# A change to a kernel

A Trainium2 kernel in raw Bass. Each change is traced through the code before it is run; then its result is given, and at the end why.

## The inputs

From the reference program:

~~~python
kernel_name = 'mk_prb_d1_jaxref_r4_b363d1'
_drawn_inputs = setup_inputs
def setup_inputs(seed: int=0):
    np.random.seed(seed)
    _w = jnp.asarray
    def _L0_attn_setup():
        import jax, jax.numpy as jnp
        import numpy as np
        BSZ, L, D, N = (2, 512, 256, 16)
        key = jax.random.key(seed)
        ks = jax.random.split(key, 6)
        x = jax.random.normal(ks[0], (BSZ, L, D), dtype=jnp.float32)
        A = -0.5 - 0.5 * jax.random.uniform(ks[1], (D, N), dtype=jnp.float32)
        s = 1.0 / np.sqrt(D)
        W_delta = jax.random.normal(ks[2], (D, D), dtype=jnp.float32) * s
        delta_bias = jnp.zeros((D,), dtype=jnp.float32)
        W_B = jax.random.normal(ks[3], (D * N, D), dtype=jnp.float32) * s
        W_C = jax.random.normal(ks[4], (D * N, D), dtype=jnp.float32) * s
        return {'x': x, 'A': A, 'W_delta': W_delta, 'delta_bias': delta_bias, 'W_B': W_B, 'W_C': W_C}
    _L0_attn_in = _L0_attn_setup()
    def _L0_ffn_setup():
        import jax, jax.numpy as jnp
        import numpy as np
        E = 8
        K = 2
        D = 256
        P = 1024
        key = jax.random.key(seed)
        ks = jax.random.split(key, 8)
        s = lambda fan_in: 1.0 / np.sqrt(fan_in)
        x = jax.random.normal(ks[0], (2, 512, D), dtype=jnp.float32)
        W1 = jax.random.normal(ks[1], (E, D, P), dtype=jnp.float32) * s(D)
        b1 = jax.random.normal(ks[2], (E, P), dtype=jnp.float32) * 0.01
        W2 = jax.random.normal(ks[3], (E, P, D), dtype=jnp.float32) * s(P)
        b2 = jax.random.normal(ks[4], (E, D), dtype=jnp.float32) * 0.01
        Wr = jax.random.normal(ks[5], (D, E), dtype=jnp.float32) * s(D)
        br = jax.random.normal(ks[6], (E,), dtype=jnp.float32) * 0.01
        return {'x': x, 'W1': W1, 'b1': b1, 'W2': W2, 'b2': b2, 'Wr': Wr, 'br': br}
    _L0_ffn_in = _L0_ffn_setup()
    _d = {'L0_attn_x': _L0_attn_in['x'], 'L0_attn_A': _L0_attn_in['A'], 'L0_attn_W_delta': _L0_attn_in['W_delta'], 'L0_attn_delta_bias': _L0_attn_in['delta_bias'], 'L0_attn_W_B': _L0_attn_in['W_B'], 'L0_attn_W_C': _L0_attn_in['W_C'], 'L0_ffn_W1': _L0_ffn_in['W1'], 'L0_ffn_b1': _L0_ffn_in['b1'], 'L0_ffn_W2': _L0_ffn_in['W2'], 'L0_ffn_b2': _L0_ffn_in['b2'], 'L0_ffn_Wr': _L0_ffn_in['Wr'], 'L0_ffn_br': _L0_ffn_in['br']}
    _x0 = _d['L0_attn_x']
    _d['L0_attn_x'] = jax.random.normal(jax.random.fold_in(jax.random.key(seed), 1), (2, 2048, 256), dtype=_x0.dtype)
    del _x0
    return _d
def setup_inputs(seed=0):
    import zlib
    import numpy as np
    out = dict(_drawn_inputs(seed))
    spreads = {'L0_attn_delta_bias': (0.0, 0.1)}
    factors = {'L0_ffn_b1': 38.052, 'L0_ffn_b2': 25.632, 'L0_ffn_br': 5.714}
    for name, (base, spread) in spreads.items():
        noise = np.random.default_rng([zlib.crc32(name.encode()), seed]).standard_normal(out[name].shape)
        drawn = base * np.exp(spread * noise) if base else spread * noise
        out[name] = jnp.asarray(drawn.astype(out[name].dtype))
    for name, factor in factors.items():
        out[name] = (out[name] * factor).astype(out[name].dtype)
    return out
~~~

## The kernel

This version passes the check below. Parts that the changes do not touch are left out, as marked.

~~~python
from contextlib import ExitStack
import concourse.bass as bass
import concourse.mybir as mybir
from concourse.alu_op_type import AluOpType as ALU
F32 = mybir.dt.float32
F16 = mybir.dt.float16
I32 = mybir.dt.int32
U32 = mybir.dt.uint32
ACT = mybir.ActivationFunctionType
AX = mybir.AxisListType
P = 128
B, L, D = 2, 2048, 256
T = B * L
N = 16
E = 8
F = 1024
KC = D // P
FC = F // P
NT = T // P
CH = 512
CT = CH // P
NCH = T // CH
RCH = L // CH
EPS = 1e-5
WSCALE = 64.0
BT = 256
BS = BT // P
NBLK = 2 * T // BT + E - 1
NSLOT = NBLK * BT
MAXB = T // BT
BIG = 3.0e38
TILES = KC * N
PIECE = 1024
NPIECE = 4
class Chain:
    def __init__(self, eng, sem):
        self.eng, self.sem, self.n = eng, sem, 0
# ... lines 38 to 51 left out
def softplus_parts(nc, act, keep, src, z_ready, z_count, chain, chain_at, taken, ln_done):
# ... lines 53 to 59 left out
    act.wait_ge(chain, chain_at + KC)
    nc.scalar.activation(keep["zt"][:], keep["zt"][:], ACT.Exp, scale=-1.0).then_inc(chain, 1)
    act.wait_ge(chain, chain_at + (KC + 1))
    nc.scalar.activation(keep["zt"][:], keep["zt"][:], ACT.Ln, bias=1.0).then_inc(ln_done, 1)
def prologue(nc, io, keep, banks, ctx):
    def sb(name, shape, dt):
        return ctx.enter_context(nc.sbuf_tensor(name, shape, dt))
    def sem(name):
        return ctx.enter_context(nc.semaphore(name))
    GN = 2
    GW = GN * D
    NG = N // GN
    stB, stC = (keep["yall"][:, m:m + 2].rearrange("p a b c -> p (a b c)").rearrange(
        "p (r c m) -> p r c m", r=2, c=KC) for m in (0, 2))
    xall = keep["xall"]
    xcur = sb("xcur", [P, 2, CT, D], F32)
# ... lines 76 to 86 left out
    ones = sb("ones", [P, P], F16)
    tri = sb("tri", [P, P], F16)
    rev = sb("rev", [P, E], F32)
    thr = sb("thr", [P, MAXB], F32)
    blk = sb("blk", [P, NBLK], F32)
    one_r = sb("one_r", [P, NT * E], F32)
    zero = keep["yall"][:, NCH - 1, 0, 0:D]
    rel, zt, dcur = keep["rel"], keep["zt"], keep["dcur"]
    small_in = sem("small_in")
    wgrp_in = [sem("wgrp_in0"), sem("wgrp_in1")]
    x_in = [sem("x_in0"), sem("x_in1")]
    consts = sem("consts")
    zero_set = sem("zero_set")
    b_hi = sem("b_hi")
    b_lo = sem("b_lo")
    c_hi = sem("c_hi")
    c_lo = sem("c_lo")
    wd_hi = sem("wd_hi")
    wd_lo = sem("wd_lo")
    stat_chain = sem("stat_chain")
    act_chain = sem("act_chain")
    var_ready = sem("var_ready")
    std_ready = sem("std_ready")
    xn_ready = sem("xn_ready")
    xn_kept = sem("xn_kept")
    xt_ready = sem("xt_ready")
    xt_hi = sem("xt_hi")
    xt_lo = sem("xt_lo")
    gap_ready = sem("gap_ready")
    gap_exp = sem("gap_exp")
    cnt_ready = sem("cnt_ready")
    cnt_sum = sem("cnt_sum")
    sc_ready = sem("sc_ready")
    z_ready = sem("z_ready")
    z_chain = sem("z_chain")
    ln_ready = sem("ln_ready")
    delta_ready = sem("delta_ready")
    wb_v = io["WBT"].rearrange("(c p) m -> p c m", p=P)
    wc_v = io["WCT"].rearrange("(c p) m -> p c m", p=P)
    x_v = io["x"].rearrange("b (i p) d -> p b i d", p=P)
    WB = keep["WB"][:].rearrange("p h c n d -> p h c (n d)")
    WC = keep["WC"][:].rearrange("p h c n d -> p h c (n d)")
    xT = keep["xT"]
    def router_sb(name):
        return sb(name, [P, NT, E], F32)
    sc, oh1, oh2, tmp = router_sb("sc"), router_sb("oh1"), router_sb("oh2"), router_sb("tmp")
    mx = sb("mx", [P, 2, NT], F32)
    top = sb("top", [P, NT], F32)
    M = sb("M", [P, E, NT], F32)
    cs = sb("cs", [P, E, NT], F32)
    rowc = sb("rowc", [P, E], F16)
    before = sb("before", [P, E], F32)
# ... lines 139 to 144 left out
    ebf = sb("ebf", [P, NBLK], F32)
    def xt_at(part, kc, i, par, lo=0, n=CH):
        return xT[:, bass.ds(i * 2 + par, 1), part, kc, lo:lo + n].squeeze(1)
    block = ctx.enter_context(nc.Block())
    @block.sync
    def _(sp):
        for b in range(B):
            sp.dma_start(xall[:, b * NT // B:(b + 1) * NT // B, :], x_v[:, b, :, :]).then_inc(x_in[b], 16)
        sp.dma_start(stWd[:], io["WdT"].rearrange("(c p) m -> p c m", p=P)).then_inc(small_in, 16)
        sp.dma_start(stWr[:], io["Wr"].rearrange("(c p) m -> p c m", p=P)).then_inc(small_in, 16)
        sp.dma_start(brb[:], io["br"].partition_broadcast(P)).then_inc(small_in, 16)
        sp.dma_start(keep["A"][:], io["A"].rearrange("(h p) n -> p h n", p=P)).then_inc(small_in, 16)
        sp.dma_start(keep["dbias"][:], io["dbias"]).then_inc(small_in, 16)
        with sp.Fori(0, NG // 2) as i:
            for par in range(2):
                sp.wait_ge(b_lo, i * 2 + (par + 1))
                sp.wait_ge(c_lo, i * 2 + (par + 1))
                at = i * (2 * GW) + par * GW
                sp.dma_start(stB[:, par], wb_v[:, :, bass.ds(at, GW)]).then_inc(wgrp_in[par], 16)
                sp.dma_start(stC[:, par], wc_v[:, :, bass.ds(at, GW)]).then_inc(wgrp_in[par], 16)
        sp.wait_ge(zero_set, 1)
        sp.dma_start(io["xs"].rearrange("(p r) d -> p r d", p=P),
                     zero.unsqueeze(1).broadcast_to([P, NSLOT // P, D])).then_inc(keep["zeros_out"], 16)
    @block.gpsimd
    def _(pool):
        pool.sem_inc(c_lo, 2)
        pool.sem_inc(xn_kept, 2)
        nc.gpsimd.memset(zero, 0.0).then_inc(zero_set, 1)
        nc.gpsimd.memset(ident[:], 0.0)
        nc.gpsimd.memset(tri[:], 1.0)
        nc.gpsimd.memset(ones[:], 1.0)
        nc.gpsimd.memset(one_r[:], 1.0).then_inc(consts, 1)
        pool.wait_ge(consts, 1)
        nc.gpsimd.affine_select(out=ident[:], in_=ident[:], compare_op=ALU.not_equal, fill=1.0, base=0,
                                pattern=[[-1, P]], channel_multiplier=1)
        nc.gpsimd.affine_select(out=tri[:], in_=tri[:], compare_op=ALU.is_gt, fill=0.0, base=0,
                                pattern=[[1, P]], channel_multiplier=-1)
        nc.gpsimd.iota(rev[:], pattern=[[-1, E]], base=E, channel_multiplier=0,
                       allow_small_or_imprecise_dtypes=True)
        nc.gpsimd.iota(thr[:], pattern=[[BT, MAXB]], base=0, channel_multiplier=0,
                       allow_small_or_imprecise_dtypes=True)
        nc.gpsimd.iota(blk[:], pattern=[[1, NBLK]], base=0, channel_multiplier=0,
                       allow_small_or_imprecise_dtypes=True).then_inc(consts, 1)
        with pool.Fori(0, NG // 2) as i:
            for par in range(2):
                pool.wait_ge(xn_ready, i * 2 + (par + 1))
                nc.gpsimd.tensor_copy(xall[:, bass.ds(i * (2 * CT) + par * CT, CT), :], xcur[:, par]).then_inc(xn_kept, 1)
                pool.wait_ge(c_hi, i * 2 + (par + 1))
                at = i * (2 * GW) + par * GW
                nc.gpsimd.tensor_tensor(WC[:, 1, :, bass.ds(at, GW)], stC[:, par], WC[:, 0, :, bass.ds(at, GW)],
                                        ALU.subtract).then_inc(c_lo, 1)
        pool.wait_ge(ln_ready, 1)
        nc.gpsimd.tensor_tensor(dcur[:, 0], rel[:, 0], zt[:, 0], ALU.add).then_inc(delta_ready, 1)
        pool.wait_ge(delta_ready, 1)
    @block.scalar
    def _(act):
        act.wait_ge(small_in, 80)
        nc.scalar.activation(stWd[:], stWd[:], ACT.Copy, scale=WSCALE).then_inc(act_chain, 1)
        nc.scalar.activation(stWr[:], stWr[:], ACT.Copy, scale=WSCALE).then_inc(act_chain, 1)
        act.wait_ge(act_chain, 2)
        nc.scalar.activation(Wd[:, 0], stWd[:], ACT.Copy).then_inc(wd_hi, 1)
        nc.scalar.activation(Wr[:, 0], stWr[:], ACT.Copy).then_inc(wd_hi, 1)
        act.wait_ge(var_ready, 1)
        nc.scalar.activation(va[:], vb[:], ACT.Sqrt).then_inc(std_ready, 1)
        def weight_group(i, par):
            at = i * (2 * GW) + par * GW
            act.wait_ge(wgrp_in[par], i * 32 + 32)
            nc.scalar.activation(stC[:, par], stC[:, par], ACT.Copy, scale=WSCALE).then_inc(act_chain, 1)
            nc.scalar.activation(WB[:, 0, :, bass.ds(at, GW)], stB[:, par], ACT.Copy, scale=WSCALE).then_inc(b_hi, 1)
            act.wait_ge(act_chain, i * 2 + (par + 3))
            nc.scalar.activation(WC[:, 0, :, bass.ds(at, GW)], stC[:, par], ACT.Copy).then_inc(c_hi, 1)
        with act.Fori(0, NCH // 2) as i:
            for par in range(2):
                weight_group(i, par)
                for kc in range(KC):
                    act.wait_ge(xt_ready, i * (2 * KC) + ((par + 2) * KC + kc + 1))
                    nc.scalar.activation(xt_at(0, kc, i, par), banks[par * KC + kc][:], ACT.Copy).then_inc(xt_hi, 1)
        softplus_parts(nc, act, keep, banks[4:6], z_ready, 1, z_chain, 0, None, ln_ready)
        act.wait_ge(gap_ready, 1)
        nc.scalar.activation(keep["w"][:, 1, :], keep["w"][:, 0, :], ACT.Exp).then_inc(gap_exp, 1)
    @block.vector
    def _(dve):
        v = nc.vector
        dve.sem_inc(b_lo, 2)
        dve.sem_inc(xt_lo, 2 * KC)
        for b in range(B):
            dve.wait_ge(x_in[b], 16)
            with dve.Fori(b * (NT // B // 4), (b + 1) * (NT // B // 4)) as i:
                for q in range(4):
                    one = bass.ds(i * 4 + q, 1)
                    v.bn_stats(stats[:, one, :].rearrange("p a b -> p (a b)"),
                               xall[:, one, :].rearrange("p a b -> p (a b)")).then_inc(stat_chain, 1)
        ch = Chain(dve, stat_chain)
        ch.n = NT
# ... lines 239 to 258 left out
        with dve.Fori(0, NCH // 2) as i:
            for par in range(2):
                dve.wait_ge(xn_kept, i * 2 + (par + 1))
                dve.wait_ge(xt_ready, i * (2 * KC) + KC * (par + 1))
                for q in range(CT):
                    t = i * (2 * CT) + (par * CT + q)
                    ins = v.tensor_scalar(xcur[:, par, q, :], xall[:, bass.ds(t, 1), :].rearrange("p a b -> p (a b)"),
                                          mean[:, bass.ds(t, 1)], rstd[:, bass.ds(t, 1)],
                                          ALU.subtract, ALU.mult)
                ins.then_inc(xn_ready, 1)
            for par in range(2):
                at = i * (2 * GW) + par * GW
                dve.wait_ge(b_hi, i * 2 + (par + 1))
                v.scalar_tensor_tensor(WB[:, 1, :, bass.ds(at, GW)], stB[:, par], WSCALE, WB[:, 0, :, bass.ds(at, GW)],
                                       ALU.mult, ALU.subtract).then_inc(b_lo, 1)
                for kc in range(KC):
                    dve.wait_ge(xt_hi, i * (2 * KC) + (par * KC + kc + 1))
# ... lines 276 to 298 left out
        last = cs[:, :, NT - 1]
# ... lines 300 to 321 left out
        ch.run(v.tensor_scalar(keep["eblk"][:], ebf[:], float(E - 1), None, ALU.min))
# ... lines 323 to 327 left out
    def _(pe):
        mm = nc.tensor.matmul
        pe.sem_inc(xt_ready, 2 * KC)
        pe.wait_ge(consts, 2)
        pe.wait_ge(wd_lo, 2)
        with pe.Fori(0, NCH // 2) as i:
            for par in range(2):
                pe.wait_ge(xn_ready, i * 2 + par + 1)
                pe.wait_ge(xt_lo, i * (2 * KC) + KC * (par + 1))
                for kc in range(KC):
                    for q in range(CT):
                        ins = nc.tensor.transpose(banks[par * KC + kc][:, q * P:(q + 1) * P],
                                                  xcur[:, par, q, kc * P:(kc + 1) * P], ident[:])
                    ins.then_inc(xt_ready, 1)
            for par in range(2):
                at = i * (2 * CH) + par * CH
                pe.wait_ge(xt_lo, i * (2 * KC) + (par + 3) * KC)
                for q in range(CT):
                    n = 0
                    for kc in range(KC):
                        for a, b in ((0, 0), (0, 1), (1, 0), (1, 1)):
                            n += 1
                            ins = mm(banks[6][:, bass.ds(i * (2 * CT * E) + (par * CT + q) * E, E)],
                                     xt_at(a, kc, i, par, q * P, P), Wr[:, b, kc, :],
                                     start=(n == 1), stop=(n == 4 * KC))
                ins.then_inc(sc_ready, 1)
        project_z(nc, keep, banks[4:6], 0, z_ready)
        pe.wait_ge(cnt_ready, 1)
        mm(banks[7][:, 0:E], tri[:], rowc[:], start=True, stop=True)
        mm(banks[7][:, E:2 * E], ones[:], rowc[:], start=True, stop=True).then_inc(cnt_sum, 1)
def scan_phase(nc, io, keep, banks, ctx, row):
    split_weights, combine = row == 0, row == 1
    def sb(name, shape, dt):
        return ctx.enter_context(nc.sbuf_tensor(f"{name}_{row}", shape, dt))
    def sem(name):
        return ctx.enter_context(nc.semaphore(f"{name}_{row}"))
    AR = 4
# ... lines 365 to 372 left out
    xT, WB, WC, A = keep["xT"], keep["WB"], keep["WC"], keep["A"]
# ... lines 374 to 389 left out
    U_CR, UX_CR, H_CR, HC_CR, ACC_CR, ST_CR, D_CR = 2, 1, AR, 2, 1, AR, 1
    ACCS = TILES - KC
    Z_AT, Z_LOG, D_NEXT, D_HERE = 3, 6, 20, 2
# ... lines 393 to 401 left out
    if combine:
# ... lines 403 to 405 left out
        xres = sb("xres", [P, 2, CT, D], F32)
        ob = sb("ob", [P, 2, CT, D], F32)
        sidx = sb("sidx", [P, 2, 2, CT], U32)
        ycur_done = sem("ycur_done")
        idx_done = sem("idx_done")
        turned = sem("turned")
        gathered = [sem("gathered0"), sem("gathered1")]
        xres_in = [sem("xres_in0"), sem("xres_in1")]
        o_ready = sem("o_ready")
        o_step = sem("o_step")
        o_used = sem("o_used")
        out_sent = [sem("out_sent0"), sem("out_sent1")]
    STEPS = 2 * CT
    def tile(s):
        return s // N, s % N
    def chunk(t, c):
        return t[:, bass.ds(c + row * RCH, 1)].squeeze(1)
    def group_chunk(c, g, last):
        return NCH - 1 if last and g == 0 else c + 3 * g
    def group_at(c, g, last):
        return c * 2 + (1 - g if last else g)
    def group_tiles(c, g, last):
        return bass.ds(group_chunk(c, g, last) * CT, CT)
    def chunks(eng, body):
        if combine:
            with eng.Fori(0, RCH - 1) as c:
                body(c, False)
            body(RCH - 1, True)
        else:
            with eng.Fori(0, RCH) as c:
                body(c, False)
    PIECES = E * NPIECE // RCH
    EPC = E // RCH
    STRIDE = TILES // PIECES
    def store_piece(sp, c, k):
        ex = c * EPC + k // NPIECE
        sp.wait_ge(p_lo, c * PIECES + (k + 1 + 2))
        sp.dma_start(io["wsplit"][bass.ds(ex, 1), :, k % NPIECE, :, :].rearrange("a p h f -> p (a h) f"),
                     whl[:, k % 2]).then_inc(piece_out[k % 2], 16)
    block = ctx.enter_context(nc.Block())
    @block.sync
    def _(sp):
        if split_weights:
            with sp.Fori(0, RCH) as c:
                for k in range(PIECES):
                    par = k % 2
                    ex = c * EPC + k // NPIECE
                    pc = k % NPIECE
                    sp.wait_ge(p_lo, c * PIECES + (k + 1))
                    if pc < KC:
                        src = io["W1"][bass.ds(ex, 1), pc * P:(pc + 1) * P, :].rearrange("a p f -> p (a f)")
                        sp.dma_start(wst[:, par, :], src).then_inc(piece_in[par], 16)
                    else:
                        fc = (pc - KC) * (FC // 2)
                        src = io["W2"][bass.ds(ex, 1), fc * P:(fc + FC // 2) * P, :]\
                            .rearrange("a (c p) d -> p (a c) d", p=P)
                        sp.dma_start(wst[:, par, :].rearrange("p (c d) -> p c d", d=D), src).then_inc(piece_in[par], 16)
                    if k >= 1:
                        store_piece(sp, c, k - 1)
                store_piece(sp, c, PIECES - 1)
            for par in range(2):
                sp.wait_ge(piece_out[par], (RCH * PIECES // 2 + 1) * 16)
        def body(c, last):
            order = (1, 0) if last else (0, 1)
            for g in order:
                sp.wait_ge(o_used, c * 2 + (g + 1))
                sp.dma_start(xres[:, g], io["x_tok"][:, group_tiles(c, g, last), :]).then_inc(xres_in[g], 16)
            for g in order:
                sp.wait_ge(o_ready, group_at(c, g, last) + 1)
                sp.dma_start(io["out_tok"][:, group_tiles(c, g, last), :], ob[:, g]).then_inc(out_sent[g], 16)
        if combine:
            chunks(sp, body)
            for g in range(2):
                sp.wait_ge(out_sent[g], (RCH + 1) * 16)
    @block.scalar
    def _(act):
        act.sem_inc(state_saved, ST_CR)
        if split_weights:
            act.wait_ge(keep["zeros_out"], 16)
        act.sem_inc(z_taken, KC)
        def save_state(c, s):
            act.wait_ge(h_done, c * TILES + (s + 1 + H_CR))
            nc.scalar.activation(state[:, s:s + 1], hb[:, s % AR, CH - 1:CH], ACT.Copy).then_inc(state_saved, 1)
        def body(c, last):
            for s in range(TILES):
                hf, n = tile(s)
                if n == 0:
                    act.wait_ge(delta_done, c * 2 + (hf + 1))
                act.wait_ge(h_done, c * TILES + (s + 1))
                nc.scalar.activation(aexp[:, s % AR], dcur[:, hf, :], ACT.Exp,
                                     scale=A[:, hf, n:n + 1]).then_inc(a_ready, 1)
                if s >= 3:
                    save_state(c, s - 3)
                if s == Z_LOG and not last:
                    act.wait_ge(delta_done, c * 2 + 2)
                    softplus_parts(nc, act, keep, Ops, z_ready, c + 1, z_chain, c * (KC + 1), z_taken, ln_done)
                if split_weights and s % STRIDE == 1:
                    k = s // STRIDE
                    par = k % 2
                    act.wait_ge(piece_in[par], (c * (PIECES // 2) + (k // 2 + 1)) * 16)
                    nc.scalar.activation(wst[:, par, :], wst[:, par, :], ACT.Copy, scale=WSCALE).then_inc(p_scaled, 1)
                    act.wait_ge(piece_out[par], (c * (PIECES // 2) + (k // 2 + 1)) * 16)
                    act.wait_ge(p_scaled, c * PIECES + (k + 1))
                    nc.scalar.activation(whl[:, par, 0, :], wst[:, par, :], ACT.Copy).then_inc(p_hi, 1)
                if combine and s in (5, 19) and not (last and s == 5):
                    take_y(c, s // 19, last)
            for s in range(TILES - 3, TILES):
                save_state(c, s)
            if last:
                take_y(c, 0, last)
        def take_y(c, g, last):
            act.wait_ge(acc_done, (c + (1 if last and g == 0 else 0)) * ACCS + 1)
            act.wait_ge(turned, group_at(c, g, last) + 1)
            nc.scalar.activation(ycur[:, g], yall[:, bass.ds(group_chunk(c, g, last), 1)].squeeze(1), ACT.Copy,
                                 scale=1.0 / (WSCALE * WSCALE)).then_inc(ycur_done, 1)
        chunks(act, body)
    @block.gpsimd
    def _(pool):
        pool.sem_inc(ux_done, UX_CR)
        pool.sem_inc(delta_done, D_CR)
        if split_weights:
            pool.sem_inc(p_lo, 2)
            pool.sem_inc(piece_out[0], 16)
            pool.sem_inc(piece_out[1], 16)
            pool.wait_ge(keep["zeros_out"], 16)
        if combine:
            pool.sem_inc(out_sent[0], 16)
            pool.sem_inc(out_sent[1], 16)
        def body(c, last, scatter=()):
            pool.wait_ge(ux_done, c * TILES + 1)
            nc.gpsimd.tensor_tensor(x32[:], chunk(xT, c)[:, 0], chunk(xT, c)[:, 1], ALU.add).then_inc(x32_done, 1)
            pool.wait_ge(x32_done, c + 1)
            if combine:
                pool.wait_ge(o_used, c * 2 + 2)
                for g in range(2):
                    ins = nc.gpsimd.tensor_copy(sidx[:, g], keep["slot"][:, :, group_tiles(c, g, last)])
                ins.then_inc(idx_done, 1)
                pool.wait_ge(idx_done, c + 1)
            for s in range(TILES):
                hf, n = tile(s)
                pool.wait_ge(u_done, c * TILES + (s + 1 + U_CR))
                pool.wait_ge(h_done, c * TILES + (s + AR - 1))
                nc.gpsimd.tensor_tensor(uxb[:, s % 2], ub[:, s % 2], x32[:, hf], ALU.mult).then_inc(ux_done, 1)
                if s == D_HERE:
                    pool.wait_ge(a_ready, c * TILES + 1)
                    nc.gpsimd.tensor_tensor(dcur[:, 1], rel[:, 1], zt[:, 1], ALU.add).then_inc(delta_done, 1)
                if s == D_NEXT and not last:
                    pool.wait_ge(a_ready, c * TILES + N)
                    pool.wait_ge(ln_done, c + 1)
                    nc.gpsimd.tensor_tensor(dcur[:, 0], rel[:, 0], zt[:, 0], ALU.add).then_inc(delta_done, 1)
                if split_weights and s % STRIDE == 3:
                    k = s // STRIDE
                    par = k % 2
                    pool.wait_ge(p_hi, c * PIECES + (k + 1))
                    nc.gpsimd.tensor_tensor(whl[:, par, 1, :], wst[:, par, :], whl[:, par, 0, :],
                                            ALU.subtract).then_inc(p_lo, 1)
                for i, k in scatter[s:s + 1]:
                    nc.gpsimd.indirect_dma_start(
                        out=io["xs"], out_offset=bass.IndirectOffsetOnAxis(keep["slot"][:, k, i:i + 1], 0),
                        in_=keep["xall"][:, i, :], in_offset=None).then_inc(keep["scattered"], 16)
                if combine and s < 4 * CT:
                    g, q, k = s // (2 * CT), s % (2 * CT) // 2, s % 2
                    nc.gpsimd.indirect_dma_start(
                        out=gat[:, g, q, k, :], out_offset=None, in_=io["ys"],
                        in_offset=bass.IndirectOffsetOnAxis(sidx[:, g, k, q:q + 1], 0)).then_inc(gathered[g], 16)
        if split_weights:
            todo = [(i, k) for i in range(NT) for k in range(2)]
            straight = len(todo) // TILES
            for c in range(straight):
                body(c, False, todo[c * TILES:(c + 1) * TILES])
            with pool.Fori(straight, RCH) as c:
                body(c, False)
            pool.wait_ge(keep["scattered"], len(todo) * 16)
        else:
            chunks(pool, body)
    @block.vector
    def _(dve):
        v = nc.vector
        dve.sem_inc(u_done, U_CR)
        dve.sem_inc(h_done, H_CR)
        dve.sem_inc(hc_done, HC_CR)
        dve.sem_inc(acc_done, ACC_CR)
        if combine:
            dve.sem_inc(o_used, 2)
            dve.sem_inc(o_step, STEPS)
        v.memset(state[:], 0.0)
        def u_op(c, s):
            dve.wait_ge(a_ready, c * TILES + (s + 1))
            dve.wait_ge(B_ready, c * TILES + (s + 1))
            v.scalar_tensor_tensor(ub[:, s % 2], aexp[:, s % AR], -1.0, Bps[s % 2][:], ALU.add,
                                   ALU.mult).then_inc(u_done, 1)
        def scan_op(c, s):
            dve.wait_ge(ux_done, c * TILES + (s + 1 + UX_CR))
            dve.wait_ge(state_saved, c * TILES + (s + 1))
            v.tensor_tensor_scan(hb[:, s % AR], aexp[:, s % AR], uxb[:, s % 2], state[:, s:s + 1],
                                 ALU.mult, ALU.add).then_inc(h_done, 1)
        def hc_op(c, s):
            hf, n = tile(s)
            dve.wait_ge(C_ready, c * TILES + (s + 1))
            dve.wait_ge(h_done, c * TILES + (s + 1 + H_CR))
            dst = Yps[hf][:] if n == 0 else hcb[:, s % 2]
            v.scalar_tensor_tensor(dst, hb[:, s % AR], keep["rA"][:, hf, n:n + 1], Cps[s % 2][:], ALU.mult,
                                   ALU.mult).then_inc(hc_done, 1)
        def acc_op(c, s):
            hf, n = tile(s)
            if n == 0:
                return
            dve.wait_ge(hc_done, c * TILES + (s + 1 + HC_CR))
            dve.wait_ge(acc_done, c * ACCS + (hf * (N - 1) + n - 1 + ACC_CR))
            dst = chunk(yall, c)[:, hf] if n == N - 1 else Yps[hf][:]
            v.tensor_tensor(dst, Yps[hf][:], hcb[:, s % 2], ALU.add).then_inc(acc_done, 1)
        def out_op(c, g, k, last):
            q = k % CT
            at = group_at(c, g, last)
            tok = bass.ds(group_chunk(c, g, last) * CT + q, 1)
            if k < CT:
                if k == 0:
                    dve.wait_ge(gathered[g], c * (2 * CT * 16) + 2 * CT * 16)
                    dve.wait_ge(out_sent[g], c * 16 + 16)
                    dve.wait_ge(turned, at + 3)
                v.scalar_tensor_tensor(ob[:, g, q], gat[:, g, q, 0], keep["w"][:, 0, tok],
                                       Ops[q // 2][:, q % 2 * D:(q % 2 + 1) * D], ALU.mult, ALU.add).then_inc(o_step, 1)
            elif k < STEPS:
                dve.wait_ge(o_step, at * STEPS + (q + 1 + STEPS))
                v.scalar_tensor_tensor(ob[:, g, q], gat[:, g, q, 1], keep["w"][:, 1, tok], ob[:, g, q],
                                       ALU.mult, ALU.add).then_inc(o_step, 1)
            else:
                dve.wait_ge(xres_in[g], c * 16 + 16)
                dve.wait_ge(o_step, at * STEPS + 2 * STEPS)
                v.tensor_tensor(ob[:, g], ob[:, g], xres[:, g], ALU.add).then_inc(o_ready, 1)
                dve.wait_ge(o_ready, at + 1)
                dve.sem_inc(o_used, 1)
        def body(c, last):
            for s in range(TILES):
                u_op(c, s)
                if s >= 1:
                    scan_op(c, s - 1)
                if s >= 2:
                    acc_op(c, s - 2)
                if s >= 1:
                    hc_op(c, s - 1)
                if combine and not last and 10 <= s <= 10 + STEPS:
                    out_op(c, 0, s - 10, last)
                if combine and s >= 23:
                    out_op(c, 1, s - 23, last)
            scan_op(c, TILES - 1)
            acc_op(c, TILES - 2)
            hc_op(c, TILES - 1)
            acc_op(c, TILES - 1)
            if last:
                for k in range(STEPS + 1):
                    out_op(c, 0, k, last)
        chunks(dve, body)
    @block.tensor
    def _(pe):
        mm = nc.tensor.matmul
        if combine:
            pe.sem_inc(turned, 2)
        def project(bank, W, c, s, done):
            hf, n = tile(s)
            k = 0
            for kc in range(KC):
                for a, b in ((0, 0), (0, 1), (1, 0)):
                    k += 1
                    ins = mm(bank[:], W[:, a, kc, n, hf * P:(hf + 1) * P], chunk(xT, c)[:, b, kc, :],
                             start=(k == 1), stop=(k == 3 * KC))
            ins.then_inc(done, 1)
        def project_c(c, s):
            pe.wait_ge(hc_done, c * TILES + (s + 1))
            project(Cps[s % 2], WC, c, s, C_ready)
        def turn(c, g, last):
            pe.wait_ge(ycur_done, group_at(c, g, last) + 1)
            pe.wait_ge(o_step, group_at(c, g, last) * STEPS + CT)
            pe.wait_ge(z_taken, (c + (0 if last else 1)) * KC + KC)
            for q in range(CT):
                for hf in range(KC):
# ... lines 682 to 685 left out
        def body(c, last):
            for s in range(TILES):
                pe.wait_ge(u_done, c * TILES + (s + 1))
                project(Bps[s % 2], WB, c, s, B_ready)
                if s >= 1:
                    project_c(c, s - 1)
                if s == Z_AT and not last:
                    if combine:
                        pe.wait_ge(o_step, c * (2 * STEPS) + CT)
                    pe.wait_ge(z_taken, c * KC + KC)
                    project_z(nc, keep, Ops, c + (row * RCH + 1), z_ready)
                if combine and s == 8 and not last:
                    turn(c, 0, last)
                if combine and s == 21:
                    turn(c, 1, last)
            project_c(c, TILES - 1)
            if last:
                turn(c, 0, last)
        chunks(pe, body)
def expert_phase(nc, io, keep, banks, ctx):
    def sb(name, shape, dt):
        return ctx.enter_context(nc.sbuf_tensor(name, shape, dt))
    def sem(name):
        return ctx.enter_context(nc.semaphore(name))
# ... lines 710 to 720 left out
    w1_in = [sem("w1_in0"), sem("w1_in1")]
# ... lines 722 to 733 left out
    PAIRS = FC // 2
    xs_v = io["xs"].rearrange("(b s p) d -> p b s d", s=BS, p=P)
    ys_v = io["ys"].rearrange("(b s p) d -> p b s d", s=BS, p=P)
    block = ctx.enter_context(nc.Block())
    @block.sync
    def _(sp):
        def load(b, par):
            ex = sp.value_load(keep["eblk"][0:1, bass.ds(b, 1)], min_val=0, max_val=E - 1)
            sp.wait_ge(T_done, b + 1)
            sp.dma_start(xb[:, par], xs_v[:, bass.ds(b, 1)].rearrange("p b s d -> p (b s) d")).then_inc(xb_in[par], 16)
            sp.wait_ge(H_done, b * PAIRS + PAIRS)
            sp.wait_ge(gelu_done, b * FC + FC)
            sp.dma_start(w1[:, par], io["wsplit"][bass.ds(ex, 1), :, 0:KC].rearrange("a p c h f -> p (a c) h f"))\
                .then_inc(w1_in[par], 16)
            sp.dma_start(b1[:, par], io["b1"][bass.ds(ex, 1)].rearrange("a p c -> p (a c)")).then_inc(w1_in[par], 16)
        def store(b, par):
            sp.wait_ge(y_taken, b + (1 + 2))
            sp.dma_start(ys_v[:, bass.ds(b, 1)].rearrange("p b s d -> p (b s) d"), yo[:, par]).then_inc(y_out[par], 16)
        sp.sem_inc(y_out[0], 16)
        sp.sem_inc(y_out[1], 16)
        sp.wait_ge(keep["scattered"], 2 * NT * 16)
        load(0, 0)
        load(1, 1)
        with sp.Fori(0, NBLK // 2 - 1) as i:
            for par in range(2):
                load(i * 2 + (2 + par), par)
                store(i * 2 + par, par)
        load(NBLK - 1, 0)
        store(NBLK - 3, 0)
        store(NBLK - 2, 1)
        store(NBLK - 1, 0)
        sp.wait_ge(y_out[0], (NBLK // 2 + 2) * 16)
        sp.wait_ge(y_out[1], (NBLK // 2 + 1) * 16)
    @block.gpsimd
    def _(pool):
        def load(b, par):
            ex = pool.value_load(keep["eblk"][0:1, bass.ds(b, 1)], min_val=0, max_val=E - 1)
            pool.wait_ge(y_taken, b + 1)
            pool.dma_start(w2[:, par].rearrange("p c h f d -> p c h (f d)"),
                           io["wsplit"][bass.ds(ex, 1), :, KC:NPIECE].rearrange("a p c h f -> p (a c) h f"))\
                .then_inc(w2_in[par], 16)
            pool.dma_start(b2[:, par], io["b2"][bass.ds(ex, 1), :].broadcast_to([P, D])).then_inc(w2_in[par], 16)
        with pool.Fori(0, NBLK // 2) as i:
            for par in range(2):
                load(i * 2 + par, par)
        load(NBLK - 1, 0)
    @block.tensor
    def _(pe):
        mm = nc.tensor.matmul
# ... lines 783 to 793 left out
        def hidden(b, par, half):
            pe.wait_ge(xlo_done, b + 1 + 2)
            pe.wait_ge(w1_in[par], half * 32 + 32)
            for fc in range(FC):
                if fc % 2 == 0:
# ... lines 799 to 837 left out
    def _(act):
        act.sem_inc(gelu_done, 2 * FC)
        def x_high(b, par):
            act.wait_ge(T_done, b + 1 + 2)
            act.wait_ge(H_done, b * PAIRS + PAIRS)
            nc.scalar.activation(xbt[:, par, 0].rearrange("p c s -> p (c s)"), Tps[par][:], ACT.Copy).then_inc(xhi_done, 1)
        def gelus(b, par, half):
            act.wait_ge(w1_in[par], half * 32 + 32)
            for fc in range(FC):
                if fc % 2 == 0:
                    act.wait_ge(H_done, b * PAIRS + (fc // 2 + 1 + 2 * PAIRS))
                if fc % (FC // 2) == 0:
                    act.wait_ge(hlo_done, b * 2 + (fc // (FC // 2) + 1 + 2))
                nc.scalar.activation(h32[:, fc, :], Hps[fc // 2][:, fc % 2 * BT:(fc % 2 + 1) * BT],
                                     ACT.Gelu_apprx_tanh, bias=b1[:, par, fc:fc + 1],
                                     scale=1.0 / WSCALE).then_inc(gelu_done, 1)
        x_high(0, 0)
        with act.Fori(0, NBLK // 2) as i:
            gelus(i * 2, 0, i)
            x_high(i * 2 + 1, 1)
            gelus(i * 2 + 1, 1, i)
            x_high(i * 2 + 2, 0)
        gelus(NBLK - 1, 0, NBLK // 2)
    @block.vector
    def _(dve):
        v = nc.vector
        dve.sem_inc(xlo_done, 2)
        dve.sem_inc(hlo_done, 4)
        dve.sem_inc(y_taken, 2)
        def x_low(b, par):
            dve.wait_ge(xhi_done, b + 1)
            v.tensor_tensor(xbt[:, par, 1].rearrange("p c s -> p (c s)"), Tps[par][:],
                            xbt[:, par, 0].rearrange("p c s -> p (c s)"), ALU.subtract).then_inc(xlo_done, 1)
        def split_h(b, par):
            dve.wait_ge(Y_done, b + 1)
            for q in range(2):
                fs = slice(q * (FC // 2), (q + 1) * (FC // 2))
                dve.wait_ge(gelu_done, b * FC + ((q + 1) * (FC // 2) + 2 * FC))
                v.tensor_copy(hs[:, par, 0, fs, :], h32[:, fs, :]).then_inc(hhi_done, 1)
                dve.wait_ge(hhi_done, b * 2 + (q + 1))
                v.tensor_tensor(hs[:, par, 1, fs, :], h32[:, fs, :], hs[:, par, 0, fs, :],
                                ALU.subtract).then_inc(hlo_done, 1)
        def take_y(b, par, half):
            dve.wait_ge(Y_done, b + 1 + 2)
            dve.wait_ge(y_out[par], half * 16 + 16)
            v.scalar_tensor_tensor(yo[:, par], Yps[par][:].rearrange("p (s d) -> p s d", d=D), 1.0 / WSCALE,
                                   b2[:, par].unsqueeze(1).broadcast_to([P, BS, D]), ALU.mult,
                                   ALU.add).then_inc(y_taken, 1)
        x_low(0, 0)
        split_h(0, 0)
        x_low(1, 1)
        with dve.Fori(0, NBLK // 2 - 1) as i:
            split_h(i * 2 + 1, 1)
            x_low(i * 2 + 2, 0)
            take_y(i * 2, 0, i)
            split_h(i * 2 + 2, 0)
            x_low(i * 2 + 3, 1)
            take_y(i * 2 + 1, 1, i)
        split_h(NBLK - 2, 1)
        x_low(NBLK - 1, 0)
        take_y(NBLK - 3, 0, NBLK // 2 - 1)
        split_h(NBLK - 1, 0)
        take_y(NBLK - 2, 1, NBLK // 2 - 1)
        take_y(NBLK - 1, 0, NBLK // 2)
def program(nc, io):
    io["xs"] = nc.dram_tensor("xs", [NSLOT, D], F32).ap()
    io["ys"] = nc.dram_tensor("ys", [NSLOT, D], F32).ap()
    io["wsplit"] = nc.dram_tensor("wsplit", [E, P, NPIECE, 2, PIECE], F16).ap()
    io["x_tok"] = io["x"].rearrange("b (i p) d -> p (b i) d", p=P)
    io["out_tok"] = io["out"].rearrange("b (i p) d -> p (b i) d", p=P)
    with ExitStack() as ctx:
        keep = {}
        def kp(name, shape, dt):
            keep[name] = ctx.enter_context(nc.sbuf_tensor(f"k_{name}", shape, dt))
# ... lines 912 to 926 left out
        keep["scattered"] = ctx.enter_context(nc.semaphore("scattered"))
        keep["zeros_out"] = ctx.enter_context(nc.semaphore("zeros_out"))
        banks = [ctx.enter_context(nc.psum_tensor(f"bank{i}", [P, 512], F32)) for i in range(8)]
        with ExitStack() as rows:
            keep["xall"] = rows.enter_context(nc.sbuf_tensor("xall", [P, NT, D], F32))
# ... lines 932 to 939 left out
def kernel(**inputs):
# ... lines 941 to 960 left out
    io = {k: nc.dram_tensor(f"in_{k}", v.shape, mybir.dt.from_np(v.dtype), kind="ExternalInput").ap()
          for k, v in arrays.items()}
    io["out"] = nc.dram_tensor("out", (B, L, D), F32, kind="ExternalOutput").ap()
# ... lines 964 to 967 left out
~~~

## The check

Each version is built for the chip and then run in the instruction-level simulator with its race detector on. The run must end, and the outputs must be finite and agree with the reference within bounds. A version can fail by a data race, a semaphore race, a deadlock, NaN or inf, wrong values, a read of memory that it has not written, or a refusal by the build. The simulator fills memory that was never written with NaN and refuses most reads of bytes that still belong to an earlier tile.

## Change 1, to the kernel above

~~~diff
--- before.py
+++ after.py
@@ -90,11 +90,13 @@
     thr = sb("thr", [P, MAXB], F32)
     blk = sb("blk", [P, NBLK], F32)
     one_r = sb("one_r", [P, NT * E], F32)
+    wscale = sb("wscale", [P, 1], F32)
     zero = keep["yall"][:, NCH - 1, 0, 0:D]
     rel, zt, dcur = keep["rel"], keep["zt"], keep["dcur"]
     small_in = sem("small_in")
     wgrp_in = [sem("wgrp_in0"), sem("wgrp_in1")]
-    x_in = [sem("x_in0"), sem("x_in1")]
+    XP = 4
+    x_in = [sem(f"x_in{k}") for k in range(XP)]
     consts = sem("consts")
     zero_set = sem("zero_set")
     b_hi = sem("b_hi")
@@ -109,6 +111,7 @@
     std_ready = sem("std_ready")
     xn_ready = sem("xn_ready")
     xn_kept = sem("xn_kept")
+    c_scaled = sem("c_scaled")
     xt_ready = sem("xt_ready")
     xt_hi = sem("xt_hi")
     xt_lo = sem("xt_lo")
@@ -123,7 +126,6 @@
     delta_ready = sem("delta_ready")
     wb_v = io["WBT"].rearrange("(c p) m -> p c m", p=P)
     wc_v = io["WCT"].rearrange("(c p) m -> p c m", p=P)
-    x_v = io["x"].rearrange("b (i p) d -> p b i d", p=P)
     WB = keep["WB"][:].rearrange("p h c n d -> p h c (n d)")
     WC = keep["WC"][:].rearrange("p h c n d -> p h c (n d)")
     xT = keep["xT"]
@@ -148,8 +150,9 @@
     block = ctx.enter_context(nc.Block())
     @block.sync
     def _(sp):
-        for b in range(B):
-            sp.dma_start(xall[:, b * NT // B:(b + 1) * NT // B, :], x_v[:, b, :, :]).then_inc(x_in[b], 16)
+        for k in range(XP):
+            tiles = slice(k * NT // XP, (k + 1) * NT // XP)
+            sp.dma_start(xall[:, tiles, :], io["x_tok"][:, tiles, :]).then_inc(x_in[k], 16)
         sp.dma_start(stWd[:], io["WdT"].rearrange("(c p) m -> p c m", p=P)).then_inc(small_in, 16)
         sp.dma_start(stWr[:], io["Wr"].rearrange("(c p) m -> p c m", p=P)).then_inc(small_in, 16)
         sp.dma_start(brb[:], io["br"].partition_broadcast(P)).then_inc(small_in, 16)
@@ -168,11 +171,11 @@
     @block.gpsimd
     def _(pool):
         pool.sem_inc(c_lo, 2)
-        pool.sem_inc(xn_kept, 2)
         nc.gpsimd.memset(zero, 0.0).then_inc(zero_set, 1)
         nc.gpsimd.memset(ident[:], 0.0)
         nc.gpsimd.memset(tri[:], 1.0)
         nc.gpsimd.memset(ones[:], 1.0)
+        nc.gpsimd.memset(wscale[:], WSCALE)
         nc.gpsimd.memset(one_r[:], 1.0).then_inc(consts, 1)
         pool.wait_ge(consts, 1)
         nc.gpsimd.affine_select(out=ident[:], in_=ident[:], compare_op=ALU.not_equal, fill=1.0, base=0,
@@ -187,9 +190,11 @@
                        allow_small_or_imprecise_dtypes=True).then_inc(consts, 1)
         with pool.Fori(0, NG // 2) as i:
             for par in range(2):
-                pool.wait_ge(xn_ready, i * 2 + (par + 1))
-                nc.gpsimd.tensor_copy(xall[:, bass.ds(i * (2 * CT) + par * CT, CT), :], xcur[:, par]).then_inc(xn_kept, 1)
                 pool.wait_ge(c_hi, i * 2 + (par + 1))
+                nc.gpsimd.tensor_tensor(stC[:, par], stC[:, par],
+                                        wscale[:].unsqueeze(2).broadcast_to(list(stC[:, par].shape)),
+                                        ALU.mult).then_inc(c_scaled, 1)
+                pool.wait_ge(c_scaled, i * 2 + (par + 1))
                 at = i * (2 * GW) + par * GW
                 nc.gpsimd.tensor_tensor(WC[:, 1, :, bass.ds(at, GW)], stC[:, par], WC[:, 0, :, bass.ds(at, GW)],
                                         ALU.subtract).then_inc(c_lo, 1)
@@ -209,10 +214,8 @@
         def weight_group(i, par):
             at = i * (2 * GW) + par * GW
             act.wait_ge(wgrp_in[par], i * 32 + 32)
-            nc.scalar.activation(stC[:, par], stC[:, par], ACT.Copy, scale=WSCALE).then_inc(act_chain, 1)
             nc.scalar.activation(WB[:, 0, :, bass.ds(at, GW)], stB[:, par], ACT.Copy, scale=WSCALE).then_inc(b_hi, 1)
-            act.wait_ge(act_chain, i * 2 + (par + 3))
-            nc.scalar.activation(WC[:, 0, :, bass.ds(at, GW)], stC[:, par], ACT.Copy).then_inc(c_hi, 1)
+            nc.scalar.activation(WC[:, 0, :, bass.ds(at, GW)], stC[:, par], ACT.Copy, scale=WSCALE).then_inc(c_hi, 1)
         with act.Fori(0, NCH // 2) as i:
             for par in range(2):
                 weight_group(i, par)
@@ -225,11 +228,12 @@
     @block.vector
     def _(dve):
         v = nc.vector
+        dve.sem_inc(xn_kept, 2)
         dve.sem_inc(b_lo, 2)
         dve.sem_inc(xt_lo, 2 * KC)
-        for b in range(B):
-            dve.wait_ge(x_in[b], 16)
-            with dve.Fori(b * (NT // B // 4), (b + 1) * (NT // B // 4)) as i:
+        for k in range(XP):
+            dve.wait_ge(x_in[k], 16)
+            with dve.Fori(k * NT // XP // 4, (k + 1) * NT // XP // 4) as i:
                 for q in range(4):
                     one = bass.ds(i * 4 + q, 1)
                     v.bn_stats(stats[:, one, :].rearrange("p a b -> p (a b)"),
@@ -266,6 +270,9 @@
                                           mean[:, bass.ds(t, 1)], rstd[:, bass.ds(t, 1)],
                                           ALU.subtract, ALU.mult)
                 ins.then_inc(xn_ready, 1)
+                dve.wait_ge(xn_ready, i * 2 + (par + 1))
+                v.tensor_scalar(xall[:, bass.ds(i * (2 * CT) + par * CT, CT), :], xcur[:, par], 1.0, None,
+                                ALU.mult).then_inc(xn_kept, 1)
             for par in range(2):
                 at = i * (2 * GW) + par * GW
                 dve.wait_ge(b_hi, i * 2 + (par + 1))
@@ -413,7 +420,6 @@
         xres_in = [sem("xres_in0"), sem("xres_in1")]
         o_ready = sem("o_ready")
         o_step = sem("o_step")
-        o_used = sem("o_used")
         out_sent = [sem("out_sent0"), sem("out_sent1")]
     STEPS = 2 * CT
     def tile(s):
@@ -434,9 +440,13 @@
         else:
             with eng.Fori(0, RCH) as c:
                 body(c, False)
+    def add_x(eng, ops, c, g, last):
+        eng.wait_ge(xres_in[g], c * 16 + 16)
+        eng.wait_ge(o_step, group_at(c, g, last) * STEPS + 2 * STEPS)
+        ops.tensor_tensor(ob[:, g], ob[:, g], xres[:, g], ALU.add).then_inc(o_ready, 1)
     PIECES = E * NPIECE // RCH
     EPC = E // RCH
-    STRIDE = TILES // PIECES
+    STRIDE = 3
     def store_piece(sp, c, k):
         ex = c * EPC + k // NPIECE
         sp.wait_ge(p_lo, c * PIECES + (k + 1 + 2))
@@ -468,10 +478,10 @@
         def body(c, last):
             order = (1, 0) if last else (0, 1)
             for g in order:
-                sp.wait_ge(o_used, c * 2 + (g + 1))
+                sp.wait_ge(o_ready, c * 2 + (g + 1))
                 sp.dma_start(xres[:, g], io["x_tok"][:, group_tiles(c, g, last), :]).then_inc(xres_in[g], 16)
             for g in order:
-                sp.wait_ge(o_ready, group_at(c, g, last) + 1)
+                sp.wait_ge(o_ready, group_at(c, g, last) + 3)
                 sp.dma_start(io["out_tok"][:, group_tiles(c, g, last), :], ob[:, g]).then_inc(out_sent[g], 16)
         if combine:
             chunks(sp, body)
@@ -499,7 +509,7 @@
                 if s == Z_LOG and not last:
                     act.wait_ge(delta_done, c * 2 + 2)
                     softplus_parts(nc, act, keep, Ops, z_ready, c + 1, z_chain, c * (KC + 1), z_taken, ln_done)
-                if split_weights and s % STRIDE == 1:
+                if split_weights and s % STRIDE == 1 and s // STRIDE < PIECES:
                     k = s // STRIDE
                     par = k % 2
                     act.wait_ge(piece_in[par], (c * (PIECES // 2) + (k // 2 + 1)) * 16)
@@ -531,12 +541,13 @@
         if combine:
             pool.sem_inc(out_sent[0], 16)
             pool.sem_inc(out_sent[1], 16)
+            pool.sem_inc(o_ready, 2)
         def body(c, last, scatter=()):
             pool.wait_ge(ux_done, c * TILES + 1)
             nc.gpsimd.tensor_tensor(x32[:], chunk(xT, c)[:, 0], chunk(xT, c)[:, 1], ALU.add).then_inc(x32_done, 1)
             pool.wait_ge(x32_done, c + 1)
             if combine:
-                pool.wait_ge(o_used, c * 2 + 2)
+                pool.wait_ge(o_ready, c * 2 + 2)
                 for g in range(2):
                     ins = nc.gpsimd.tensor_copy(sidx[:, g], keep["slot"][:, :, group_tiles(c, g, last)])
                 ins.then_inc(idx_done, 1)
@@ -553,16 +564,20 @@
                     pool.wait_ge(a_ready, c * TILES + N)
                     pool.wait_ge(ln_done, c + 1)
                     nc.gpsimd.tensor_tensor(dcur[:, 0], rel[:, 0], zt[:, 0], ALU.add).then_inc(delta_done, 1)
-                if split_weights and s % STRIDE == 3:
+                if split_weights and s % STRIDE == 2 and s // STRIDE < PIECES:
                     k = s // STRIDE
                     par = k % 2
                     pool.wait_ge(p_hi, c * PIECES + (k + 1))
                     nc.gpsimd.tensor_tensor(whl[:, par, 1, :], wst[:, par, :], whl[:, par, 0, :],
                                             ALU.subtract).then_inc(p_lo, 1)
-                for i, k in scatter[s:s + 1]:
+                for i, k in scatter[s // 2:s // 2 + 1] if s % 2 == 0 else ():
                     nc.gpsimd.indirect_dma_start(
                         out=io["xs"], out_offset=bass.IndirectOffsetOnAxis(keep["slot"][:, k, i:i + 1], 0),
                         in_=keep["xall"][:, i, :], in_offset=None).then_inc(keep["scattered"], 16)
+                if combine and s == 19 and not last:
+                    add_x(pool, nc.gpsimd, c, 0, last)
+                if combine and s == 31:
+                    add_x(pool, nc.gpsimd, c, 1, last)
                 if combine and s < 4 * CT:
                     g, q, k = s // (2 * CT), s % (2 * CT) // 2, s % 2
                     nc.gpsimd.indirect_dma_start(
@@ -570,11 +585,8 @@
                         in_offset=bass.IndirectOffsetOnAxis(sidx[:, g, k, q:q + 1], 0)).then_inc(gathered[g], 16)
         if split_weights:
             todo = [(i, k) for i in range(NT) for k in range(2)]
-            straight = len(todo) // TILES
-            for c in range(straight):
-                body(c, False, todo[c * TILES:(c + 1) * TILES])
-            with pool.Fori(straight, RCH) as c:
-                body(c, False)
+            for c in range(RCH):
+                body(c, False, todo[c * len(todo) // RCH:(c + 1) * len(todo) // RCH])
             pool.wait_ge(keep["scattered"], len(todo) * 16)
         else:
             chunks(pool, body)
@@ -586,7 +598,6 @@
         dve.sem_inc(hc_done, HC_CR)
         dve.sem_inc(acc_done, ACC_CR)
         if combine:
-            dve.sem_inc(o_used, 2)
             dve.sem_inc(o_step, STEPS)
         v.memset(state[:], 0.0)
         def u_op(c, s):
@@ -630,11 +641,7 @@
                 v.scalar_tensor_tensor(ob[:, g, q], gat[:, g, q, 1], keep["w"][:, 1, tok], ob[:, g, q],
                                        ALU.mult, ALU.add).then_inc(o_step, 1)
             else:
-                dve.wait_ge(xres_in[g], c * 16 + 16)
-                dve.wait_ge(o_step, at * STEPS + 2 * STEPS)
-                v.tensor_tensor(ob[:, g], ob[:, g], xres[:, g], ALU.add).then_inc(o_ready, 1)
-                dve.wait_ge(o_ready, at + 1)
-                dve.sem_inc(o_used, 1)
+                add_x(dve, v, c, g, last)
         def body(c, last):
             for s in range(TILES):
                 u_op(c, s)
@@ -644,10 +651,10 @@
                     acc_op(c, s - 2)
                 if s >= 1:
                     hc_op(c, s - 1)
-                if combine and not last and 10 <= s <= 10 + STEPS:
+                if combine and not last and 10 <= s < 10 + STEPS:
                     out_op(c, 0, s - 10, last)
-                if combine and s >= 23:
-                    out_op(c, 1, s - 23, last)
+                if combine and 22 <= s < 22 + STEPS:
+                    out_op(c, 1, s - 22, last)
             scan_op(c, TILES - 1)
             acc_op(c, TILES - 2)
             hc_op(c, TILES - 1)
@@ -737,10 +744,11 @@
     block = ctx.enter_context(nc.Block())
     @block.sync
     def _(sp):
-        def load(b, par):
-            ex = sp.value_load(keep["eblk"][0:1, bass.ds(b, 1)], min_val=0, max_val=E - 1)
+        def load_slots(b, par):
             sp.wait_ge(T_done, b + 1)
             sp.dma_start(xb[:, par], xs_v[:, bass.ds(b, 1)].rearrange("p b s d -> p (b s) d")).then_inc(xb_in[par], 16)
+        def load_w1(b, par):
+            ex = sp.value_load(keep["eblk"][0:1, bass.ds(b, 1)], min_val=0, max_val=E - 1)
             sp.wait_ge(H_done, b * PAIRS + PAIRS)
             sp.wait_ge(gelu_done, b * FC + FC)
             sp.dma_start(w1[:, par], io["wsplit"][bass.ds(ex, 1), :, 0:KC].rearrange("a p c h f -> p (a c) h f"))\
@@ -752,16 +760,24 @@
         sp.sem_inc(y_out[0], 16)
         sp.sem_inc(y_out[1], 16)
         sp.wait_ge(keep["scattered"], 2 * NT * 16)
-        load(0, 0)
-        load(1, 1)
-        with sp.Fori(0, NBLK // 2 - 1) as i:
-            for par in range(2):
-                load(i * 2 + (2 + par), par)
-                store(i * 2 + par, par)
-        load(NBLK - 1, 0)
-        store(NBLK - 3, 0)
-        store(NBLK - 2, 1)
-        store(NBLK - 1, 0)
+        load_slots(0, 0)
+        load_w1(0, 0)
+        load_slots(1, 1)
+        load_w1(1, 1)
+        load_slots(2, 0)
+        load_w1(2, 0)
+        load_slots(3, 1)
+        with sp.Fori(0, (NBLK - 5) // 2) as i:
+            for m in range(2):
+                load_w1(i * 2 + (m + 3), (m + 1) % 2)
+                load_slots(i * 2 + (m + 4), m)
+                store(i * 2 + m, m)
+        load_w1(NBLK - 2, 1)
+        load_slots(NBLK - 1, 0)
+        store(NBLK - 5, 0)
+        load_w1(NBLK - 1, 0)
+        for b in range(NBLK - 4, NBLK):
+            store(b, b % 2)
         sp.wait_ge(y_out[0], (NBLK // 2 + 2) * 16)
         sp.wait_ge(y_out[1], (NBLK // 2 + 1) * 16)
     @block.gpsimd
@@ -773,6 +789,7 @@
                            io["wsplit"][bass.ds(ex, 1), :, KC:NPIECE].rearrange("a p c h f -> p (a c) h f"))\
                 .then_inc(w2_in[par], 16)
             pool.dma_start(b2[:, par], io["b2"][bass.ds(ex, 1), :].broadcast_to([P, D])).then_inc(w2_in[par], 16)
+        pool.wait_ge(w1_in[0], 32)
         with pool.Fori(0, NBLK // 2) as i:
             for par in range(2):
                 load(i * 2 + par, par)
~~~

### Trace

1. Hunks in order.
 - Prologue: new `wscale` [P,1]; `x_in` becomes four semaphores; new `c_scaled`; `x_v` goes, and `x_tok` feeds four loads.
 - Pool stops copying `xcur` to `xall` and instead scales `stC` in place; ACT casts `stC` straight to `WC` with scale.
 - DVE seeds `xn_kept` and copies `xcur` to `xall`.
 - Scan: `o_used` goes; `add_x` is new; `STRIDE` is 3; SP waits move to `o_ready`; ACT and Pool piece steps are guarded and moved.
 - Pool seeds `o_ready` with 2, scatters on even steps, and runs `add_x` at s=19 and s=31; row 0 is unrolled over c.
 - DVE group 1 runs at s=22..29, and DVE keeps `add_x` only for the last group 0.
 - Expert: `load` splits into `load_slots` and `load_w1`, reordered; Pool waits `w1_in[0]` at 32.

2. `x` loads. `x_tok` is assigned in `program` as "b (i p) d -> p (b i) d". Slices are tiles 0:8, 8:16, 16:24, 24:32. The DVE loop bounds are `k * NT // XP // 4` = 0, 2, 4, 6, 8, four tiles per trip. Each tile is read after its own `x_in[k]` reaches 16. Closed.

3. `wscale` and `stC`. The memset of `wscale` comes before the `one_r` memset that raises `consts`, and Pool waits for `consts`. All cores fill their own partitions, and the later multiply reads the same ones. The broadcast turns [P,1,1] into [P,KC,GW]. Could the in-place multiply overtake ACT's read? Pool waits `c_hi` at i*2+par+1, raised by ACT's read of `stC`. The subtract waits `c_scaled` at 1, 2, ..., 8. SP reloads `stC[:, par]` only at `c_lo` i*2+par+1 with credit 2. Scaling by 64 inside the cast gives the same fp16 value as before. All operands are in SBUF, so Pool may touch them.

4. `xn_kept`. DVE seeds 2. At i=0, par=0 it waits 1, writes four slices of `xcur[:,0]`, raises `xn_ready` to 1, waits for 1, then rewrites `xall` tiles 0:4 and raises `xn_kept` to 3. At i=1, par=0 it waits 3. The last trip (i=3, par=1) waits 8, with the count at 9 by then. PE's reads of `xcur` are covered by `xt_ready` as before. The scatter reads `xall` in a later block. No hole here.

5. Weight pieces, row 0. `PIECES` is 8. ACT acts at s=1,4,...,22 for k=0..7; s=25 gives 8 and is excluded. Pool acts at s=2,5,...,23. Could ACT at 3k+1 and Pool at 3k+2 block each other? Pool waits for `p_hi` of piece k, which ACT issues at 3k+1. ACT there needs `h_done` up to scan 3k-2 (from `save_state(c, s - 3)`), which needs only Pool's product 3k-2. It also needs the SP load of k, which waits for `p_lo` of k-2, issued by Pool at 3k-4. No cycle. The store of k-2 likewise needs only that `p_lo`.

6. Scatter. Chunks 0..3 get 16 entries each at s//2 = 0..15, 64 in all, matching the final wait of 64*16. The `zeros_out` wait stays in front.

7. `add_x` for c=0..2. For group 0, `o_step` starts at 8 and Pool waits 16c+16, reached by DVE's eight operations at s=10..17. Those need only Pool gathers at s=0..7 and products below 19. Group 1 waits 16c+24, reached at s=29. SP's store thresholds for c=0 are 3 and 4, which Pool alone raises in order. The reload of `xres` at c=1 waits 3 and 4. Chunk 1 gathers wait `o_ready` 4, after both adds. `ob` reuse is guarded by `out_sent`. These trips are ordered.

8. Moving group 1 to s=22. PE issues `turn(c, 1, last)` at s=21, before projecting B for 22 and C for 21. DVE's operation at s=22 comes after `hc_op(c, 21)`, which needs that C. Its `turned` wait does not create a cycle on the printed lines; part of `turn` is hidden.

9. Last chunk, c=3. `o_ready` is 8 after c=0..2 (seed 2 plus six). The order is (1, 0): `group_at` gives 6 for group 1 and 7 for group 0. SP waits `o_ready` for 9, then stores `ob[:, 1]`; then waits for 10 and stores `ob[:, 0]`. The increments now come from different engines: Pool's `add_x(pool, nc.gpsimd, c, 1, last)` at s=31 and DVE's `add_x(dve, v, c, g, last)` for group 0 after the loop. Must Pool's come first?

10. Test of that order. Pool issues product 31 with `ux_done` before its add. DVE's `scan_op(c, 31)` needs only that `ux_done`. DVE's later waits are `C_ready`, `hc_done`, `acc_done`, `gathered[0]` at 512 (gathers at s=0..7), `out_sent[0]` at 64 (the chunk 2 store), `turned` at 10, `xres_in[0]` at 64 and `o_step` at 72. `turned` leads to PE, which waits `ycur_done`, `o_step` at 60 and `z_taken`; ACT's `take_y` waits `acc_done` and `turned`. `xres_in[0]` comes from an SP load that waits `o_ready` only for 7. None descends from the Pool add of group 1. The Pool add waits `xres_in[1]` and `o_step` 64, so it does not follow DVE's add either.

11. Consequence. From 8, either increment can make 9. If DVE's lands first, SP's wait for 9 passes and the store reads `ob[:, 1]` while Pool may still be writing it. The Trainium skill's overview says engines are independent and synchronise only through semaphores, so no shared queue orders the two. In the old code both adds were on DVE, and `o_ready` had one compute incrementer. In likely timing Pool wins, since DVE has nine more operations and waits for a turn; that is timing, not an order.

12. Expert loads. `NBLK` is 39, so the loop runs 17 trips. The first trip does w1 3 (slot 1), slots 4 (slot 0), store 0, w1 4 (slot 0), slots 5, store 1. The last trip reaches w1 36, slots 37, store 33. The tail covers w1 37 and 38, slots 38, stores 34..38. Parities agree with b%2. Does w1(b+3) before store(b) block? It needs hidden and GELU of b+1. `take_y(b)` on DVE needs store(b-2), already issued. The exact `T_done` placement is hidden, so this closes only on the visible lines.

13. Pool's `w1_in[0]` wait of 32 is met by the two DMAs of block 0. The next load on that semaphore waits for `H_done` 12, after `hidden(0)` has itself waited for 32. Unambiguous.

14. Weighing. Prologue, pieces, scatter and expert reordering hold on printed lines. The remaining fault is `o_ready` in the final chunk: two engines with no order between them raise a semaphore on which SP waits for the intermediate value 9. The possible read of `ob[:, 1]` follows from it, so the semaphore race ranks first. The forecast is that the race detector reports the ambiguous wait, even if the simulated timing would give right numbers.

Verdict before the run: it fails with a semaphore race (chance of passing: 14 in 100).

### Result

The version failed with a semaphore race.

~~~text
SemaphoreRace: DVE (I-6743) increments semaphore 197:o_ready_1 from 9 to 10 and is not ordered after SP (I-4774)'s wait for it >= 9, which can be met by Pool (I-5625) (incremented it to 9) and also by this update: on hardware the wait may pass after either.
~~~

## Trying a fix

Steps 9 to 11 found it: SP's wait for `o_ready_1` >= 9 counts Pool's increment to 9, and DVE's from 9 to 10 is unordered with both. The repair must put DVE's last add behind Pool's; only that `add_x` call needs it.

~~~diff
--- before.py
+++ after.py
@@ -642,4 +642,5 @@
                                        ALU.mult, ALU.add).then_inc(o_step, 1)
             else:
+                dve.wait_ge(o_ready, at + 2)
                 add_x(dve, v, c, g, last)
         def body(c, last):
~~~

DVE reaches this branch only for the last chunk's group 0, where `at` is 7, so it waits for 9. Only Pool can supply that count, which orders DVE's increment after the one SP counted. The new risk is a deadlock, but Pool's add needs group 1's `o_step` 64 and scan 30, both issued earlier on DVE. SP's final wait for 10 still counts both adds. A pass is expected. Chance of passing: 93 in 100.

The patched version passed the check.

The run confirms that DVE's wait for `o_ready` 9 ends the race without a deadlock; the patched version was not run on a chip. It cures the fault: DVE's closing increment now follows Pool's on every path. It gives up one overlap, because DVE's last add for group 0 can no longer run before or beside Pool's add for group 1. Two sentences before that run need correcting. "The repair must put DVE's last add behind Pool's" is too strict: it is enough to order DVE's increment after Pool's, or after SP's wait for 9. "Pool's add needs group 1's `o_step` 64 and scan 30" names the wrong scan: product 31, issued before Pool's add, waits for scan 29 and `u_op(c, 31)`. The add also waits for `xres_in[1]` at 64, whose SP load waits for `o_ready` 8. None of these waits needs DVE's last add, so the new wait closes no cycle. No hunk was tested alone, and the printed lines show no second place to mend.

## Why change 1 failed

An increment that a wait for at least a count did not count, but that could meet it in place of one that it counted, must be ordered after that wait or after the increments that it counted. The message applies this rule. In the passing base kernel both adds ran on DVE in queue order, with `dve.wait_ge(o_ready, at + 1)` after each. A chip could be harmed: SP could store `ob[:, 1]` before Pool has finished it.

The trace in hindsight. The forecast before the run was right. Steps 9 and 10 decided it.
Step 11 is false: "DVE has nine more operations". After product 31 come the last scan, two accumulates, one `hc_op` and eight `o_step` operations: twelve before the add.
Step 10 is false: "needs only that `ux_done`"; `scan_op` also waits on `state_saved`. The load's own wait is for 7, as that step says, but the load is queued behind the group 1 load, which waits for 8.
Step 10's list of DVE's later waits also leaves out `h_done`, which `hc_op(c, 31)` waits for and DVE itself raises.
Step 5 is false: "which needs only Pool's product 3k-2"; the same `state_saved` wait applies.
Step 7 is false: "Those need only Pool gathers at s=0..7 and products below 19"; the first of those operations also waits for `out_sent[0]` and `turned`, so for an SP store, a PE turn and ACT's `take_y`.
None changes the finding.
Steps 8 and 12 rested partly on left-out lines (`turn`, the `T_done` increments); the patched version keeps both changes and passed the simulator, which leaves the chip open.

To carry over. When one of several increments of a shared semaphore moves to another engine, list the engines that raise it in every trip, the peeled last one included, and check, for each wait on the semaphore, that every increment which the wait does not count is ordered after that wait or after the increments that it counts.
